# Graph aggregation with gated residual mix and row layer normalization

A Trainium2 kernel in raw Bass, and a series of changes to it. Each change is traced through the code, then its result is given.

The kernel handles 8192 nodes as 16 blocks of 512 rows and streams the adjacency of each block as 16 groups through the four-slot ring `adj_raw`. The scalar engine rounds each group into `adj_high`, the vector engine subtracts to get `adj_low`, and the tensor engine adds three products per chunk into one of the two halves of `y_acc`. The later steps of block b - 1 (`copy_y`, `second_product`, `gate_agg`, `mix`, `root`, `invert`, `normalize`, `store`) are placed at fixed group positions inside the stream of block b, and those of the last block follow its stream, where the vector engine normalizes half of the rows and the sync engine stores them. Each engine runs its own program, and semaphores whose counts grow with the block index order reads and writes of `rows`, `agg`, `y_t` and the small statistics buffers.

## The reference

~~~python
import numpy as np
import jax
import jax.numpy as jnp
def _softmax(x, axis=-1):
    return jax.nn.softmax(x, axis=axis)
def _gelu(x):
    return jax.nn.gelu(x, approximate=True)
def _silu(x):
    return jax.nn.silu(x)
def _sigmoid(x):
    return jax.nn.sigmoid(x)
def _layernorm(x, axis=-1, eps=1e-05):
    m = jnp.mean(x, axis=axis, keepdims=True)
    v = jnp.var(x, axis=axis, keepdims=True)
    return (x - m) / jnp.sqrt(v + eps)
def _scatter_add(tgt, idx, src, axis=0):
    return tgt.at[idx].add(src)
def _segment_sum(src, seg, n):
    return jax.ops.segment_sum(src, seg, n)
kernel_name = 'mk_adj_resnorm_d1_adj_r2_dffa20'
def setup_inputs(seed: int=0):
    np.random.seed(seed)
    _w = jnp.asarray
    def _rec_inputs():
        import jax
        import jax.numpy as jnp
        _gk = jax.random.key(seed)
        x = -0.0002928 + 1 * jax.random.normal(jax.random.fold_in(_gk, 1), (8192, 128), jnp.float32)
        _w = (1.0 + jnp.arange(8192, dtype=jnp.float32)) ** (-0.5)
        _w = _w / _w.mean()
        _pij = jnp.clip(0.000976562 * _w[:, None] * _w[None, :], 0.0, 1.0)
        _a = jax.random.uniform(jax.random.fold_in(_gk, 2), (8192, 8192)) < _pij
        _a = jnp.logical_or(_a, jnp.eye(8192, dtype=bool))
        _af = _a.astype(jnp.float32)
        _af = _af * jax.random.uniform(jax.random.fold_in(_gk, 3), (8192, 8192), jnp.float32, 0.05, 6.10351e-05)
        adj = _af
        return (x, adj)
    x, adj = _rec_inputs()
    def _L0_gnn_setup():
        import jax, jax.numpy as jnp
        import numpy as np
        N_NODES = 8192
        D_FEAT = 128
        key = jax.random.key(seed)
        k1, k2, k3, k4 = jax.random.split(key, 4)
        X = jax.random.normal(k1, (N_NODES, D_FEAT), dtype=jnp.float32)
        A_hat = jax.random.uniform(k2, (N_NODES, N_NODES), dtype=jnp.float32) / N_NODES
        w = jax.random.uniform(k3, (N_NODES,), dtype=jnp.float32)
        W_agg = jax.random.normal(k4, (D_FEAT, D_FEAT), dtype=jnp.float32) / np.sqrt(D_FEAT)
        return {'X': X, 'A_hat': A_hat, 'w': w, 'W_agg': W_agg}
    _L0_gnn_all = _L0_gnn_setup()
    _L0_gnn_in = {k: v for k, v in _L0_gnn_all.items() if k in ('w', 'W_agg')}
    del _L0_gnn_all
    return {'x': x, 'adj': adj, 'L0_gnn_w': _L0_gnn_in['w'], 'L0_gnn_W_agg': _L0_gnn_in['W_agg']}
def reference(x, adj, L0_gnn_w, L0_gnn_W_agg):
    import jax
    import jax.numpy as jnp
    def _L0_gnn_ref(X, A_hat, w, W_agg):
        import jax, jax.numpy as jnp
        import numpy as np
        N_NODES = 8192
        D_FEAT = 128
        agg = jnp.matmul(jnp.matmul(A_hat, X), W_agg)
        agg = jax.nn.relu(agg)
        s = jax.nn.sigmoid(w)[:, None]
        return s * agg + (1.0 - s) * X
    x = _layernorm(x + _L0_gnn_ref(x, adj, L0_gnn_w, L0_gnn_W_agg), axis=-1)
    return x
_drawn_inputs = setup_inputs
def setup_inputs(seed=0):
    import zlib
    import numpy as np
    out = dict(_drawn_inputs(seed))
    spreads = {}
    factors = {}
    for name, (base, spread) in spreads.items():
        noise = np.random.default_rng([zlib.crc32(name.encode()), seed]).standard_normal(out[name].shape)
        drawn = base * np.exp(spread * noise) if base else spread * noise
        out[name] = jnp.asarray(drawn.astype(out[name].dtype))
    for name, factor in factors.items():
        out[name] = (out[name] * factor).astype(out[name].dtype)
    return out
~~~

## The kernel

This version passes the check below.

~~~python
from contextlib import ExitStack
import concourse.bass as bass
from concourse import mybir
F32 = mybir.dt.float32
F32R = mybir.dt.float32r
ALU = mybir.AluOpType
ACT = mybir.ActivationFunctionType
P = 128
NODES = 8192
D = 128
EPS = 1e-5
BLOCK = 512
BLOCKS = NODES // BLOCK
LAST = BLOCKS - 1
TILES = BLOCK // P
CHUNKS = NODES // P
GROUP_CHUNKS = 4
GROUP = GROUP_CHUNKS * BLOCK
GROUPS = CHUNKS // GROUP_CHUNKS
RING = 4
ROUNDS = GROUPS // RING
ROUND_CHUNKS = RING * GROUP_CHUNKS
EDGE = 2
assert BLOCKS % 2 == 0 and GROUPS % RING == 0
X_LOADS = [(0, 8, 0), (8, 16, 1), (16, 32, 3), (32, 48, 6), (48, 64, 9)]
X_SPLITS = [(0, 2, 0), (2, 8, 1), (8, 16, 2), (16, 32, 3), (32, 48, 6), (48, 64, 10)]
COPY_AT = RING
PRODUCT_AT = RING
GATE_AT = 2 * RING
MIX_AT = 2 * RING + 1
ROOT_AT = 3 * RING - 1
INVERT_AT = 3 * RING
NORMALIZE_AT = 3 * RING + 2
STORE_AT = 3 * RING + 3
def load_of(chunk_end):
    return next(n for n, (_, end, _) in enumerate(X_LOADS) if end >= chunk_end)
def pieces_ahead_of(group, pieces):
    return [n for n, (_, _, ahead_of) in enumerate(pieces) if ahead_of == group]
def build(nc, adj_groups, x_rows, gate_w, w_agg, out_rows):
    with ExitStack() as ctx:
        def sbuf(name, shape, dtype=F32):
            return ctx.enter_context(nc.sbuf_tensor(name, shape, dtype))
        def psum(name, shape):
            return ctx.enter_context(nc.psum_tensor(name, shape, F32))
        def semaphore(name):
            return ctx.enter_context(nc.semaphore(name))
        adj_raw = sbuf("adj_raw", [P, RING, GROUP])
        adj_high = sbuf("adj_high", [P, RING, GROUP], F32R)
        adj_low = sbuf("adj_low", [P, RING, GROUP], F32R)
        x_all = sbuf("x_all", [P, CHUNKS, D])
        x_high = sbuf("x_high", [P, CHUNKS, D], F32R)
        x_low = sbuf("x_low", [P, CHUNKS, D], F32R)
        weights = sbuf("weights", [D, D])
        gate_logits = sbuf("gate_logits", [P, BLOCKS, TILES])
        gate = sbuf("gate", [P, BLOCKS, TILES])
        keep = sbuf("keep", [P, BLOCKS, TILES])
        y_t = sbuf("y_t", [D, TILES, P])
        rows = sbuf("rows", [P, TILES, D])
        stats = sbuf("stats", [P, TILES, 6])
        mean_sum = sbuf("mean_sum", [P, TILES])
        mean_gap = sbuf("mean_gap", [P, TILES])
        square_gap = sbuf("square_gap", [P, TILES])
        deviation = sbuf("deviation", [P, TILES])
        variance = sbuf("variance", [P, TILES])
        eps = sbuf("eps", [P, 1])
        std = sbuf("std", [P, TILES])
        var_eps = sbuf("var_eps", [P, TILES])
        guess = sbuf("guess", [P, TILES])
        square = sbuf("square", [P, TILES])
        product = sbuf("product", [P, TILES])
        factor = sbuf("factor", [P, TILES])
        rstd = sbuf("rstd", [P, TILES])
        shift = sbuf("shift", [P, TILES])
        y_acc = psum("y_acc", [D, 2, BLOCK])
        agg = psum("agg", [P, TILES, BLOCK])
        adj_landed = [semaphore(f"adj_landed{s}") for s in range(RING)]
        first_piece_landed = semaphore("first_piece_landed")
        last_piece_landed = semaphore("last_piece_landed")
        x_landed = [semaphore(f"x_landed{n}") for n in range(len(X_LOADS))]
        weights_landed = semaphore("weights_landed")
        logits_landed = semaphore("logits_landed")
        out_stored = semaphore("out_stored")
        x_high_ready = semaphore("x_high_ready")
        x_low_ready = semaphore("x_low_ready")
        high_ready = semaphore("high_ready")
        low_ready = semaphore("low_ready")
        group_used = semaphore("group_used")
        y_copied = semaphore("y_copied")
        agg_ready = semaphore("agg_ready")
        gated_ready = semaphore("gated_ready")
        mixed_ready = semaphore("mixed_ready")
        stats_ready = semaphore("stats_ready")
        variance_ready = semaphore("variance_ready")
        std_ready = semaphore("std_ready")
        rstd_ready = semaphore("rstd_ready")
        normed_ready = semaphore("normed_ready")
        last_normed_ready = semaphore("last_normed_ready")
        merge_step = semaphore("merge_step")
        invert_step = semaphore("invert_step")
        gate_ready = semaphore("gate_ready")
        keep_ready = semaphore("keep_ready")
        eps_ready = semaphore("eps_ready")
        block = ctx.enter_context(nc.Block())
        @block.sync
        def _(sp):
            def free_slot(round_, slot):
                sp.wait_ge(low_ready, ROUND_CHUNKS * (round_ - 1) + GROUP_CHUNKS * (slot + 1))
            def load_group(round_, slot):
                sp.dma_start(adj_raw[:, slot, :], adj_groups[round_ * RING + slot])\
                  .then_inc(adj_landed[slot], 16)
            def load_pieces(group, slot, first_landed):
                cut = EDGE * BLOCK
                sp.dma_start(adj_raw[:, slot, 0:cut], adj_groups[group, :, 0:cut])\
                  .then_inc(first_landed, 16)
                sp.dma_start(adj_raw[:, slot, cut:GROUP], adj_groups[group, :, cut:GROUP])\
                  .then_inc(adj_landed[slot], 16)
            for g in range(GROUPS):
                for n in pieces_ahead_of(g, X_LOADS):
                    c0, c1, _ = X_LOADS[n]
                    sp.dma_start(
                        x_all[:, c0:c1, :].rearrange("p (b t) d -> p b (t d)", t=TILES),
                        x_rows[c0 // TILES:c1 // TILES].rearrange("b p n -> p b n"))\
                      .then_inc(x_landed[n], 16)
                if g == 0:
                    load_pieces(0, 0, first_piece_landed)
                    continue
                if g >= RING:
                    free_slot(g // RING, g % RING)
                load_group(g // RING, g % RING)
            end = BLOCKS * ROUNDS - 1
            with sp.Fori(ROUNDS, end) as r:
                for s in range(RING):
                    free_slot(r, s)
                    load_group(r, s)
            for s in range(RING - 1):
                free_slot(end, s)
                load_group(end, s)
            free_slot(end, RING - 1)
            load_pieces(BLOCKS * GROUPS - 1, RING - 1, last_piece_landed)
            sp.wait_ge(normed_ready, BLOCKS)
            sp.wait_ge(last_normed_ready, 1)
            sp.dma_start(out_rows[LAST], rows[:, :, :].rearrange("p t d -> p (t d)")).then_inc(out_stored, 16)
            sp.wait_ge(out_stored, 16 * BLOCKS)
        @block.scalar
        def _(act):
            def split_high(slot, first, end):
                part = slice(first * BLOCK, end * BLOCK)
                nc.scalar.activation(adj_high[:, slot, part], adj_raw[:, slot, part], ACT.Copy)\
                  .then_inc(high_ready, end - first)
            def split_group(b, g, has_before, in_pieces=False, lands=None):
                slot = g % RING
                round_ = b * ROUNDS + g // RING
                if lands is not None:
                    act.wait_ge(lands, 16)
                else:
                    act.wait_ge(adj_landed[slot], 16 * (round_ + 1))
                if has_before:
                    act.wait_ge(group_used, RING * (round_ - 1) + slot + 1)
                split_high(slot, 0, EDGE if in_pieces else GROUP_CHUNKS)
                if in_pieces:
                    if lands is not None:
                        act.wait_ge(adj_landed[slot], 16 * (round_ + 1))
                    split_high(slot, EDGE, GROUP_CHUNKS)
            def split_x_high(n):
                c0, c1, _ = X_SPLITS[n]
                act.wait_ge(x_landed[load_of(c1)], 16)
                nc.scalar.activation(x_high[:, c0:c1, :], x_all[:, c0:c1, :], ACT.Copy)\
                  .then_inc(x_high_ready, 1)
            def copy_y(b, parity, first, end):
                act.wait_ge(group_used, GROUPS * (b + 1))
                nc.scalar.activation(y_t[:, first:end, :].rearrange("d t p -> d (t p)"),
                                     y_acc[:, parity, first * P:end * P], ACT.Copy)\
                  .then_inc(y_copied, end - first)
            def gate_agg(b, first_block, tile_by_tile=False):
                if not first_block:
                    act.wait_ge(out_stored, 16 * b)
                if not tile_by_tile:
                    act.wait_ge(agg_ready, TILES * (b + 1))
                for t in range(TILES):
                    if tile_by_tile:
                        act.wait_ge(agg_ready, TILES * b + t + 1)
                    nc.scalar.activation(rows[:, t, :], agg[:, t, 0:D], ACT.Relu,
                                         scale=gate[:, b, t:t + 1]).then_inc(gated_ready, 1)
            def root(b):
                act.wait_ge(variance_ready, b + 1)
                nc.scalar.activation(std[:, :], variance[:, :], ACT.Sqrt, bias=eps[:, 0:1])\
                  .then_inc(std_ready, 1)
            def normalize(b, tiles):
                act.wait_ge(rstd_ready, b + 1)
                for t in range(tiles):
                    last = nc.scalar.activation(rows[:, t, :], rows[:, t, :], ACT.Identity,
                                                scale=rstd[:, t:t + 1], bias=shift[:, t:t + 1])
                last.then_inc(normed_ready, 1)
            def store(b):
                act.wait_ge(normed_ready, b + 1)
                act.dma_start(out_rows[b], rows[:, :, :].rearrange("p t d -> p (t d)")).then_inc(out_stored, 16)
            def stream_block(b, parity, first_block):
                for g in range(GROUPS):
                    if g == COPY_AT:
                        copy_y(b - 1, 1 - parity, 0, TILES)
                    if g == GATE_AT:
                        gate_agg(b - 1, first_block)
                    if g == ROOT_AT:
                        root(b - 1)
                    if g == NORMALIZE_AT:
                        normalize(b - 1, TILES)
                    if g == STORE_AT:
                        store(b - 1)
                    ends = b is LAST and g >= GROUPS - RING
                    split_group(b, g, True, in_pieces=ends,
                                lands=last_piece_landed if ends and g == GROUPS - 1 else None)
            act.dma_start(gate_logits[:, :, :], gate_w).then_inc(logits_landed, 16)
            act.dma_start(weights[:, :], w_agg).then_inc(weights_landed, 16)
            for g in range(GROUPS):
                for n in pieces_ahead_of(g, X_SPLITS):
                    split_x_high(n)
                split_group(0, g, g >= RING, in_pieces=g == 0,
                            lands=first_piece_landed if g == 0 else None)
                if g == RING:
                    act.wait_ge(logits_landed, 16)
                    nc.scalar.activation(gate[:, :, :], gate_logits[:, :, :], ACT.Sigmoid)\
                      .then_inc(gate_ready, 1)
            act.wait_ge(eps_ready, 1)
            act.wait_ge(gate_ready, 1)
            stream_block(1, 1, True)
            with act.Fori(1, BLOCKS // 2 - 1) as pair:
                stream_block(2 * pair, 0, False)
                stream_block(2 * pair + 1, 1, False)
            stream_block(LAST - 1, 0, False)
            stream_block(LAST, 1, False)
            copy_y(LAST, 1, 0, TILES // 2)
            copy_y(LAST, 1, TILES // 2, TILES)
            gate_agg(LAST, False, tile_by_tile=True)
            root(LAST)
            normalize(LAST, TILES // 2)
        @block.vector
        def _(dve):
            def split_low(b, g, first, end):
                dve.wait_ge(high_ready, CHUNKS * b + GROUP_CHUNKS * g + end)
                slot = g % RING
                part = slice(first * BLOCK, end * BLOCK)
                nc.vector.tensor_tensor(adj_low[:, slot, part], adj_raw[:, slot, part],
                                        adj_high[:, slot, part].bitcast(F32), ALU.subtract)\
                  .then_inc(low_ready, end - first)
            def split_group(b, g, in_pieces=False):
                if in_pieces:
                    split_low(b, g, 0, EDGE)
                    split_low(b, g, EDGE, GROUP_CHUNKS)
                else:
                    split_low(b, g, 0, GROUP_CHUNKS)
            def split_x_low(n):
                c0, c1, _ = X_SPLITS[n]
                dve.wait_ge(x_high_ready, n + 1)
                nc.vector.tensor_tensor(x_low[:, c0:c1, :], x_all[:, c0:c1, :],
                                        x_high[:, c0:c1, :].bitcast(F32), ALU.subtract)\
                  .then_inc(x_low_ready, 1)
            def mix(b, tile_by_tile=False):
                if not tile_by_tile:
                    dve.wait_ge(gated_ready, TILES * (b + 1))
                for t in range(TILES):
                    if tile_by_tile:
                        dve.wait_ge(gated_ready, TILES * b + t + 1)
                    last = nc.vector.scalar_tensor_tensor(
                        rows[:, t, :], x_all[:, b * TILES + t, :], keep[:, b, t:t + 1],
                        rows[:, t, :], ALU.mult, ALU.add)
                last.then_inc(mixed_ready, 1)
                dve.wait_ge(mixed_ready, b + 1)
                for t in range(TILES):
                    last = nc.vector.bn_stats(stats[:, t, :], rows[:, t, :])
                last.then_inc(stats_ready, 1)
                dve.wait_ge(stats_ready, b + 1)
                even_mean, even_dev = stats[:, :, 1], stats[:, :, 2]
                odd_mean, odd_dev = stats[:, :, 4], stats[:, :, 5]
                MERGE_STEPS = 2
                nc.vector.tensor_tensor(mean_gap[:, :], even_mean, odd_mean, ALU.subtract)
                nc.vector.tensor_tensor(mean_sum[:, :], even_mean, odd_mean, ALU.add)
                nc.vector.tensor_tensor(deviation[:, :], even_dev, odd_dev, ALU.add)\
                  .then_inc(merge_step, 1)
                dve.wait_ge(merge_step, MERGE_STEPS * b + 1)
                nc.vector.scalar_tensor_tensor(square_gap[:, :], mean_gap[:, :], 0.25,
                                               mean_gap[:, :], ALU.mult, ALU.mult)\
                  .then_inc(merge_step, 1)
                dve.wait_ge(merge_step, MERGE_STEPS * b + 2)
                nc.vector.scalar_tensor_tensor(variance[:, :], deviation[:, :], 1.0 / D,
                                               square_gap[:, :], ALU.mult, ALU.add)\
                  .then_inc(variance_ready, 1)
            def invert(b):
                INVERT_STEPS = 5
                dve.wait_ge(std_ready, b + 1)
                nc.vector.tensor_scalar(var_eps[:, :], variance[:, :], EPS, None, ALU.add)
                nc.vector.reciprocal(guess[:, :], std[:, :]).then_inc(invert_step, 1)
                dve.wait_ge(invert_step, INVERT_STEPS * b + 1)
                nc.vector.tensor_tensor(square[:, :], guess[:, :], guess[:, :], ALU.mult)\
                  .then_inc(invert_step, 1)
                dve.wait_ge(invert_step, INVERT_STEPS * b + 2)
                nc.vector.tensor_tensor(product[:, :], square[:, :], var_eps[:, :], ALU.mult)\
                  .then_inc(invert_step, 1)
                dve.wait_ge(invert_step, INVERT_STEPS * b + 3)
                nc.vector.tensor_scalar(factor[:, :], product[:, :], -0.5, 1.5,
                                        ALU.mult, ALU.add).then_inc(invert_step, 1)
                dve.wait_ge(invert_step, INVERT_STEPS * b + 4)
                nc.vector.tensor_tensor(rstd[:, :], guess[:, :], factor[:, :], ALU.mult)\
                  .then_inc(invert_step, 1)
                dve.wait_ge(invert_step, INVERT_STEPS * b + 5)
                nc.vector.scalar_tensor_tensor(shift[:, :], mean_sum[:, :], -0.5, rstd[:, :],
                                               ALU.mult, ALU.mult).then_inc(rstd_ready, 1)
            def stream_block(b):
                for g in range(GROUPS):
                    if g == MIX_AT:
                        mix(b - 1)
                    if g == INVERT_AT:
                        invert(b - 1)
                    split_group(b, g, in_pieces=b is LAST and g >= GROUPS - RING)
            nc.vector.memset(eps[:, :], EPS).then_inc(eps_ready, 1)
            for g in range(GROUPS):
                for n in pieces_ahead_of(g, X_SPLITS):
                    split_x_low(n)
                split_group(0, g, in_pieces=g == 0)
            dve.wait_ge(gate_ready, 1)
            nc.vector.tensor_scalar(keep[:, :, :], gate[:, :, :], -1.0, 2.0,
                                    ALU.mult, ALU.add).then_inc(keep_ready, 1)
            dve.wait_ge(keep_ready, 1)
            with dve.Fori(1, LAST) as b:
                stream_block(b)
            stream_block(LAST)
            mix(LAST, tile_by_tile=True)
            invert(LAST)
            dve.wait_ge(rstd_ready, BLOCKS)
            for t in range(TILES // 2, TILES):
                last = nc.vector.tensor_scalar(rows[:, t, :], rows[:, t, :], rstd[:, t:t + 1],
                                               shift[:, t:t + 1], ALU.mult, ALU.add)
            last.then_inc(last_normed_ready, 1)
        @block.tensor
        def _(pe):
            def second_product(first, end):
                for t in range(first, end):
                    nc.tensor.matmul(agg[:, t, 0:D], y_t[:, t, :], weights[:, :],
                                     start=True, stop=True).then_inc(agg_ready, 1)
            def stream_block(b, parity, before):
                for chunk in range(CHUNKS):
                    g, c = divmod(chunk, GROUP_CHUNKS)
                    if before == 0:
                        for n, (first, _, _) in enumerate(X_SPLITS):
                            if first == chunk:
                                pe.wait_ge(x_low_ready, n + 1)
                    if c % EDGE == 0:
                        pe.wait_ge(low_ready, CHUNKS * b + chunk + EDGE)
                    if chunk == 0 and before >= 2:
                        pe.wait_ge(y_copied, TILES * (b - 1))
                    if c == 0 and g == PRODUCT_AT and before >= 1:
                        pe.wait_ge(y_copied, TILES * b)
                        if before >= 2:
                            pe.wait_ge(gated_ready, TILES * (b - 1))
                        second_product(0, TILES)
                    part = slice(c * BLOCK, (c + 1) * BLOCK)
                    for n, (x_part, adj_part) in enumerate(
                            ((x_high, adj_high), (x_high, adj_low), (x_low, adj_high))):
                        last = nc.tensor.matmul(y_acc[:, parity, :], x_part[:, chunk, :],
                                                adj_part[:, g % RING, part],
                                                start=(chunk == 0 and n == 0),
                                                stop=(chunk == CHUNKS - 1 and n == 2))
                    if c == GROUP_CHUNKS - 1:
                        last.then_inc(group_used, 1)
            stream_block(0, 0, 0)
            pe.wait_ge(weights_landed, 16)
            stream_block(1, 1, 1)
            with pe.Fori(1, BLOCKS // 2) as pair:
                stream_block(2 * pair, 0, 2)
                stream_block(2 * pair + 1, 1, 2)
            pe.wait_ge(gated_ready, TILES * LAST)
            pe.wait_ge(y_copied, TILES * LAST + TILES // 2)
            second_product(0, TILES // 2)
            pe.wait_ge(y_copied, TILES * BLOCKS)
            second_product(TILES // 2, TILES)
def kernel(x, adj, L0_gnn_w, L0_gnn_W_agg):
    import concourse.bacc as bacc
    import numpy as np
    from concourse.bass_utils import run_bass_kernel_spmd
    assert TILES == GROUP_CHUNKS
    adj_groups = np.ascontiguousarray(
        np.asarray(adj).reshape(BLOCKS, P, TILES, GROUPS, P, GROUP_CHUNKS)
        .transpose(0, 3, 4, 5, 2, 1)).reshape(BLOCKS * GROUPS, P, GROUP)
    arrays = {
        "adj_groups": adj_groups,
        "x_rows": np.ascontiguousarray(x).reshape(BLOCKS, P, TILES * D),
        "gate_w": np.ascontiguousarray(
            np.asarray(L0_gnn_w).reshape(BLOCKS, P, TILES).transpose(1, 0, 2)),
        "w_agg": np.ascontiguousarray(L0_gnn_W_agg),
    }
    nc = bacc.Bacc("TRN2", target_bir_lowering=False, num_devices=1)
    ins = [nc.dram_tensor(name, a.shape, mybir.dt.from_np(a.dtype), kind="ExternalInput").ap()
           for name, a in arrays.items()]
    out = nc.dram_tensor("out_rows", (BLOCKS, P, TILES * D), F32, kind="ExternalOutput").ap()
    build(nc, *ins, out)
    result = run_bass_kernel_spmd(nc, [arrays], core_ids=[0])
    return result.results[0]["out_rows"].reshape(NODES, D)
~~~

## The check

Each version is built for the chip and then run in the instruction-level simulator with its race detector on. The run must end, and the outputs must be finite and agree with the reference within bounds. A version can fail by a data race (a PSUM bank conflict among them), a semaphore race, a deadlock, NaN or inf, wrong values, a read of memory that it has not written, or a refusal by the build. The simulator fills memory that was never written with NaN and refuses most reads of bytes that still belong to an earlier tile.

## Change 1, to the kernel above

~~~diff
--- before.py
+++ after.py
@@ -28,10 +28,11 @@
 PRODUCT_AT = RING
 GATE_AT = 2 * RING
 MIX_AT = 2 * RING + 1
-ROOT_AT = 3 * RING - 1
-INVERT_AT = 3 * RING
-NORMALIZE_AT = 3 * RING + 2
-STORE_AT = 3 * RING + 3
+STATS_AT = 2 * RING + 2
+ROOT_AT = 11
+INVERT_AT = 12
+NORMALIZE_AT = 14
+STORE_AT = 15
 def load_of(chunk_end):
     return next(n for n, (_, end, _) in enumerate(X_LOADS) if end >= chunk_end)
 def pieces_ahead_of(group, pieces):
@@ -264,6 +265,7 @@
                         rows[:, t, :], x_all[:, b * TILES + t, :], keep[:, b, t:t + 1],
                         rows[:, t, :], ALU.mult, ALU.add)
                 last.then_inc(mixed_ready, 1)
+            def moments(b):
                 dve.wait_ge(mixed_ready, b + 1)
                 for t in range(TILES):
                     last = nc.vector.bn_stats(stats[:, t, :], rows[:, t, :])
@@ -308,6 +310,8 @@
                 for g in range(GROUPS):
                     if g == MIX_AT:
                         mix(b - 1)
+                    if g == STATS_AT:
+                        moments(b - 1)
                     if g == INVERT_AT:
                         invert(b - 1)
                     split_group(b, g, in_pieces=b is LAST and g >= GROUPS - RING)
@@ -324,6 +328,7 @@
                 stream_block(b)
             stream_block(LAST)
             mix(LAST, tile_by_tile=True)
+            moments(LAST)
             invert(LAST)
             dve.wait_ge(rstd_ready, BLOCKS)
             for t in range(TILES // 2, TILES):
~~~

The change moves the `bn_stats` and merge steps out of `mix` into a new function `moments`, called at `STATS_AT` and after the last `mix`, and writes the later stage positions as plain numbers. Two things are to be checked: whether `variance_ready` is raised for each block without the vector engine first needing work that the scalar engine queues behind `root`, and whether `rows` stays unchanged between `mix` and `moments`.

In `stream_block(b)` the vector program calls `mix(b - 1)` at group 9 and `moments(b - 1)` at `STATS_AT` = 10. Up to there it needs `gated_ready` at 4b, raised by `gate_agg` at group 8, and `high_ready` at 64b + 40, raised by the scalar split of group 9. The scalar program queues both ahead of `root(b - 1)` at group 11. Its split of group 10 waits for `group_used` at 16b + 7, which is group 6, whose low part is subtracted before `mix`. So `variance_ready` depends on nothing behind `root`. Blocks 1 to 15 give 15 increments and `moments(LAST)` the sixteenth that `root(LAST)` awaits.

Between the two calls the vector program issues only the split of group 9, which writes `adj_low`. The next writer of `rows` is `normalize(b - 1, TILES)` at group 14, behind `rstd_ready`. `invert` raises that after `std_ready`, hence after `root` and `variance_ready`, which follows the `stats_ready` wait. For the last block, `rstd_ready` at 16 holds back both normalizing halves, so `bn_stats` reads the mixed rows.

Verdict: it passes the check.

Result: the version passed the check.

## Change 2, to the kernel above

~~~diff
--- before.py
+++ after.py
@@ -264,6 +264,7 @@
                         rows[:, t, :], x_all[:, b * TILES + t, :], keep[:, b, t:t + 1],
                         rows[:, t, :], ALU.mult, ALU.add)
                 last.then_inc(mixed_ready, 1)
+            def moments(b):
                 dve.wait_ge(mixed_ready, b + 1)
                 for t in range(TILES):
                     last = nc.vector.bn_stats(stats[:, t, :], rows[:, t, :])
~~~

The change inserts the line `def moments(b):` inside the vector program, so that the statements after the `mixed_ready` increment become the body of a new function. Two things are to be checked: whether `variance_ready` reaches the count that `root` waits for in every block, and whether `mean_sum` and `variance` are written for a block before `invert` reads them.

The only `.then_inc(variance_ready, 1)` closes the merge steps, which are now the body of `moments`. `mix` ends at `last.then_inc(mixed_ready, 1)`, and `stream_block` calls `mix(b - 1)` and `invert(b - 1)`. A body that is defined and not called emits no instruction, so the count stays 0. `root(0)`, queued at `ROOT_AT` = 11 of block 1, waits for 1. The scalar engine stops there, in front of its split of group 11, with `high_ready` at 64 + 44 = 108.

The vector split of group 11 waits for `high_ready` at 112, so `low_ready` stays at 108. The tensor engine, at chunk 44 of block 1, waits for `low_ready` at 64 + 44 + 2 = 110. The sync engine's load of group 15 waits for 112.

The writes of `mean_sum` and `variance` have gone with the same body, so `invert(0)` would read unwritten bytes. It stands at group 12, behind the parked split and its own `std_ready` wait, and is not reached. All four engines wait and none can move.

Verdict: it deadlocks.

Result: the version deadlocked.

~~~text
DeadlockException: Deadlock detected!
simulate(): machine quiescent with 41 timeline(s) still parked — deadlock:
  core 0 I-1426: parked on DeviceAcquire { device: Engine { engine: PE, component: WAIT_STAGE }, role: OTHER, parts: DeviceParts { mask: 65535, mode: 0 } }
  core 0 I-1426: parked on SemWait { wait: SyncWait { sync_type: semaphore, id: 117, ant_name: Some("low_ready"), wait_mode: sem_ge_imm, wait_value: Some(110), wait_reg: None }, receive_overhead_ns: 29 }
  core 0 I-1427: parked on DeviceAcquire { device: Engine { engine: PE, component: WAIT_STAGE }, role: OTHER, parts: DeviceParts { mask: 65535, mode: 0 } }
  core 0 I-1428: parked on DeviceAcquire { device: Engine { engine: PE, component: WAIT_STAGE }, role: OTHER, parts: DeviceParts { mask: 65535, mode: 0 } }
[cut]
~~~

## Change 3, to the kernel above

~~~diff
--- before.py
+++ after.py
@@ -72,7 +72,7 @@
         rstd = sbuf("rstd", [P, TILES])
         shift = sbuf("shift", [P, TILES])
         y_acc = psum("y_acc", [D, 2, BLOCK])
-        agg = psum("agg", [P, TILES, BLOCK])
+        agg = psum("agg", [P, TILES, D])
         adj_landed = [semaphore(f"adj_landed{s}") for s in range(RING)]
         first_piece_landed = semaphore("first_piece_landed")
         last_piece_landed = semaphore("last_piece_landed")
~~~

The change shrinks the last dimension of the PSUM tensor `agg` from `BLOCK` to `D`, so that its four tiles lie next to each other. Two things are to be checked: whether a `second_product` matmul with `start=True` leaves the finished tiles of `agg` intact, and whether `gate_agg(LAST, False, tile_by_tile=True)` reads no PSUM bank that `second_product` may be writing at that time.

Each step of `second_product` is one matmul with `start=True, stop=True` over 128 columns of `agg`. The Trainium skill, page "PSUM — Partial Sum Buffer", states that such a start clears status bits across the 2 KiB bank and leaves the data. No later matmul accumulates onto a finished tile, so the neighbours keep their values.

`[P, TILES, D]` takes 4 × 128 × 4 = 2048 bytes per partition, and `y_acc` before it fills exactly two banks, so all of `agg` lies in one bank. For blocks 0 to 14 `gate_agg` waits for all four products. With `tile_by_tile=True` its first Relu waits for `agg_ready` at 4 × 15 + 0 + 1 = 61, which covers the product t = 0 alone. Both `copy_y(LAST, ...)` calls are queued ahead of it, so `y_copied` reaches 64 and passes the tensor engine's final wait. The products up to t = 3 may then write while the scalar engine reads `agg[:, 0, 0:D]`, and no line orders them. Both cover all 128 partitions, and the same page calls this a collision even at disjoint columns.

Verdict: it fails with a data race.

Result: the version failed with a data race.

~~~text
PsumBankConflict: PSUM bank conflict (core 0): Activation READ(agg) and the earlier PE WRITE(agg) both use PSUM bank 2, partitions 0-31, and nothing orders them: the earlier instruction is PE instruction #3136 and engine Activation is only synchronized with PE instructions through #3133. Two engines may not access one 2048-byte PSUM bank within the same 32-partition quadrant at the same time, reads included and whether or not their bytes overlap (here partitions 0-127 on PE and 0-127 on Activation): the bank is one single-ported RAM per partition and the hardware does not arbitrate. On trn2 the NEFF runs to completion and NRT reports TRAINIUM_NC_ERROR_TYPE_PSUM_COLLISION (NRT_EXEC_COMPLETED_WITH_ERR, code 1004), a colliding read can return corrupted data and a colliding Activation or DVE write is mostly dropped; measured for every pairing of a PE write, an Activation read or write and a DVE read or write in one block, clean across quadrants and across banks. Order the two with a semaphore wait, or put them on different banks. (neuron-cc's scheduler fences such pairs, in a pass concourse does not run; Tile serializes the accesses to each PSUM bank.)
[cut]
~~~
